# A change to a kernel

A Trainium2 kernel in raw Bass. Each change is traced through the code before it is run; then its result is given, and at the end why.

## The inputs

The reference program's inputs, by name, type and shape:

~~~text
L0_attn_x: float32 [4, 1024, 128]
L0_attn_Wq: float32 [128, 128]
L0_attn_Wk: float32 [128, 128]
L0_attn_Wv: float32 [128, 128]
L0_attn_Wo: float32 [128, 128]
L0_attn_W_down_kv: float32 [128, 32]
L0_attn_W_up_k: float32 [32, 128]
L0_attn_W_up_v: float32 [32, 128]
L0_ffn_w_router: float32 [128, 8]
L0_ffn_fc1_w: float32 [8, 128, 256]
L0_ffn_fc2_w: float32 [8, 128, 128]
L0_ffn_gate_w: float32 [128, 256]
L0_ffn_up_w: float32 [128, 256]
L0_ffn_down_w: float32 [256, 128]
~~~

## The kernel

This version passes the check below. Parts that the changes do not touch are left out, as marked.

~~~python
from contextlib import ExitStack
import numpy as np
import concourse.bass as bass
from concourse import mybir
F32 = mybir.dt.float32
F32R = mybir.dt.float32r
BF16 = mybir.dt.bfloat16
I32 = mybir.dt.int32
U32 = mybir.dt.uint32
ALU = mybir.AluOpType
ACT = mybir.ActivationFunctionType
AX_X = mybir.AxisListType.X
P = 128
HEADS = 16
HD = 8
CLAMP = 10000.0
DECAY_RATE = 0.01 * 0.01
EPS = 1e-5
# ... lines 19 to 25 stand in the diff
    pos = np.arange(S, dtype=np.float64) - S // 2
    rows = np.stack([np.exp(-DECAY_RATE * pos), np.exp(DECAY_RATE * pos)]).astype(np.float32)
    j, i = np.arange(P)[:, None].astype(np.float64), np.arange(P)[None, :].astype(np.float64)
    diag = np.exp(-2 * DECAY_RATE * np.maximum(j - i, 0.0))
# ... lines 30 to 32 left out
    rows_of = [np.tril(np.ones((8, 8)), -1), np.tril(np.ones((GROUP, GROUP)), -1), P * np.arange(GROUP * 4), np.arange(BLOCKS)]
# ... lines 34 to 38 left out
def block_kernel(nc, x, Wq, Wk, Wv, Wo, Wd, Wuk, Wuv, Wr, fc1, fc2, gate_w, up_w, down_w,
                 decay_rows, const_pack, decay_band, out):
    B, S, D = x.shape
    L = Wd.shape[1]
    E, _, F2 = fc1.shape
    F = F2 // 2
    NT = S // P
    HALF = S // 2
    CT = HALF // P
    NCH = B * 2
    QUADS = HEADS // 4
    NQ = NCH * QUADS
    TPC = QUADS * NT
    TILES = NCH * TPC
    NE = E + gate_w.shape[1] // F
    UB = 4
    UNITS = BLOCKS // UB
# ... lines 56 to 59 left out
    for c0, c1, b0, b1 in GROUPS:
# ... lines 61 to 64 left out
    sorted_dram = nc.dram_tensor("sorted_dram", (BLOCKS * P, D), F32, kind="Internal").ap()
    result_dram = nc.dram_tensor("result_dram", (BLOCKS * P, D), F32, kind="Internal").ap()
    expert_dram = nc.dram_tensor("expert_dram", (E, P, 3 * F), F32, kind="Internal").ap()
    raw_dram = nc.dram_tensor("raw_dram", (2, P, S), F32, kind="Internal").ap()
    with ExitStack() as ctx:
        def sb(name, shape, dt=F32):
            return ctx.enter_context(nc.sbuf_tensor(name, shape, dt))
        def sem(name):
            return ctx.enter_context(nc.semaphore(name))
# ... lines 74 to 76 left out
        V = sb("V", [P, 2, NT, HEADS, HD + 1])
# ... lines 78 to 80 left out
        pool_f = sb("pool_f", [P, 2, HALF])
        rows_sb = sb("rows_sb", [P, 2, S])
# ... lines 83 to 104 left out
        testv = sb("testv", [P, 6 * NCH])
        flag = sb("flag", [1, 1], I32)
        small = sb("small", [P, 832])
        onehot = sb("onehot", [P, 2, NCH, CT, E])
        counts = sb("counts", [P, GROUP, CT + 1, E])
        chosen = sb("chosen", [P, CT + 1, E])
        slots = sb("slots", [P, 2, GROUP * CT], U32)
        block_e = sb("block_e", [P, BLOCKS], I32)
        room = sb("room", [P, BLOCKS * E])
# ... lines 114 to 117 left out
        before = cpk[:, 2 * P + 64:3 * P + 64]
# ... lines 119 to 122 left out
            at[0] += n
            return cpk[:, at[0] - n:at[0]]
        before_e, before_c, steps, block_no = const_row(E * E), const_row(GROUP * GROUP), const_row(GROUP * 4), const_row(BLOCKS)
        late = stage[:, :, :, :, :, :].rearrange("p a n m v s -> p (a n m v s)").bitcast(F32)
# ... lines 127 to 134 stand in the diff
        acc = [buf[:, n, :] for buf in (x_tok, xT) for n in range(2)] + [qk[:, n, m, :] for n in range(2) for m in range(2)]
        y_blk = pflat[:, 2 * HALF:4 * HALF].rearrange("p (u s) -> p u s", u=2)
        silu = pflat[:, 4 * HALF:7 * HALF].rearrange("p (u s) -> p u s", u=3)
        hid = pflat[:, 7 * HALF:11 * HALF].rearrange("p (u s) -> p u s", u=4)
# ... lines 139 to 141 left out
        g_qk = kflat[0:HD, 0:4 * S].rearrange("d (k h s) -> d k h s", k=2, h=2)
# ... lines 143 to 146 left out
        g_stat = test[:, 4:8]
        g_part, g_acc, g_out = y_blk[:, 0, :], y_blk[:, 1, :], xT_blk[:, 0, :]
        ps = ctx.enter_context(nc.psum_tensor("ps", [P, 8, HALF], F32))
        bank = [ps[:, n, :] for n in range(8)]
# ... lines 151 to 157 stand in the diff
        first_turned, first_ready, first_kept, first_v_kept = (sem(n) for n in ("first_turned", "first_ready", "first_kept", "first_v_kept"))
        consts_done = sem("consts_done")
        dve_chain, pool_chain = sem("dve_chain"), sem("pool_chain")
        split_by_dve, split_by_pool = sem("split_by_dve"), sem("split_by_pool")
        squared = sem("squared")
        parts_stored = [sem("parts_stored0"), sem("parts_stored1")]
        first_stored = sem("first_stored")
        stack_loaded = [sem("stack_loaded0"), sem("stack_loaded1")]
        scores_ready, diag_done, exp_done, pv_done, o_evacuated = (sem(n) for n in (
            "scores_ready", "diag_done", "exp_done", "pv_done", "o_evacuated"))
# ... lines 168 to 175 stand in the diff
        var_ready, xn_ready = sem("var_ready"), sem("xn_ready")
        gap_ready, gexp_ready = sem("gap_ready"), sem("gexp_ready")
        var2_ready, rstd2_ready, out_ready = sem("var2_ready"), sem("rstd2_ready"), sem("out_ready")
        stored = sem("stored")
        test_ready = sem("test_ready")
        fast_over = sem("fast_over")
        g_x_in, g_band_in, g_raw_out, g_loaded, g_res_in, g_stored = (sem(n) for n in (
            "g_x_in", "g_band_in", "g_raw_out", "g_loaded", "g_res_in", "g_stored"))
        g_pe, g_dve, g_act, g_chain = sem("g_pe"), sem("g_dve"), sem("g_act"), sem("g_chain")
        gp_pe, gp_dve, g_pairs = sem("gp_pe"), sem("gp_dve"), sem("g_pairs_begun")
        gf_pe, gf_dve, gf_act, gf_pool = sem("gf_pe"), sem("gf_dve"), sem("gf_act"), sem("gf_pool")
# ... lines 187 to 190 left out
        for n in range(2 * TILES):
            c, kt = n // 2 // TPC, n // 2 % NT
            crossings.append(crossings[-1] + crossing(c, kt))
        def side_places(c):
            d, p = c - 1, c + 2
            z = 0 if c % 2 else 4
            places = {("xT", p): (0 if c % 2 else 2,), ("o", 4 * d + 3): (z + (1 if c % 2 else 0),),
                      ("q", p): (z + 2, z + 3) if c % 2 else (z + 1, z + 2), ("a", d): (6 if c % 2 else 7,),
                      ("k", p): (z + 8, z + 9), ("wo", d): (z + 10, z + 11), ("o", 4 * c): (z + 13,),
                      ("x", d): (z + 16,), ("norm", p): (z + 17,), ("lg", d): (z + 18, z + 19), ("o", 4 * c + 1): (z + 21,),
                      ("cnt", d): (z + 24,), ("v", p): (z + 25, z + 26), ("o", 4 * c + 2): (z + 27,)}
            if c == 0:
                places.update({("norm", 0): (14,), ("norm", 1): (15,)})
            if c == NCH - 2:
                places["flag", 0] = (12,)
            gone = [n for n in places if n[0] in ("xT", "q", "k", "v") and p >= NCH or n[0] == "norm" and n[1] >= NCH
                    or n[0] in ("a", "wo", "x", "lg", "cnt") and d < 0 or n[0] == "cnt" and d >= GROUP or n[0] == "o" and n[1] < 0]
            for n in gone:
                del places[n]
            return dict(sorted(places.items(), key=lambda item: item[1]))
        def side_names(c):
            return list(side_places(c))
        numbers = {}
        for c in range(NCH):
            for name in side_names(c):
# ... lines 216 to 234 stand in the diff
            if k + 1 < len(work) and work[k + 1][0] == "unit":
                names += [("T",) + work[k + 1]]
            if k < len(work):
                w = work[k]
                for i in range(2 if w[0] == "shared" else 1):
                    names += [("p",) + w + (i,), ("g",) + w + (i,)]
            if k:
                names += [("dn",) + work[k - 1]]
            if k in LAST_STEPS:
                names += [("last", LAST_STEPS[k])]
            return names
        by_engine = {"dve": 0, "act": 0}
        for k in range(len(work) + 1):
            for name in ring_names(k):
                eng = "act" if name[0] in ("T", "p") or name[:2] == ("dn", "unit") else "dve"
                by_engine[eng] += 1
# ... lines 251 to 260 stand in the diff
        pair_no = {w: i for i, w in enumerate(pairs)}
        def pair_user(i):
            return ("dn",) + pairs[i][:-1]
        at = [0]
# ... lines 265 to 273 left out
        weights = [small_tile(CT * 8, 1) for _ in range(NCH - GROUP)]
        stats2 = [small_tile(CT * 6, 1) for _ in range(2)]
        mv2 = [small_tile(CT * 2, 1) for _ in range(NCH)]
        var2, rstd2, shift2, w1, w2 = ([small_tile(CT) for _ in range(NCH)] for _ in range(5))
        assert at[0] <= small.shape[1], at[0]
# ... lines 279 to 283 left out
        def tok(t):
            return slice(t * P, (t + 1) * P)
# ... lines 286 to 289 left out
        def _(sp):
            def load_x(p):
                sp.dma_start(by_tile(x_tok[:, p % 2, :]), x_half[p]).then_inc(x_loaded[p % 2], 16)
            def load_res(d):
                if d >= 2:
                    sp.wait_ge(side_kept, numbers["wo", d - 2])
# ... lines 296 to 310 left out
            for v in range(2):
                sp.dma_start(rows_sb[:, v, :], decay_rows[v:v + 1, :].to_broadcast([P, S])).then_inc(s_rows, 16)
            sp.wait_ge(split_by_pool, 1)
# ... lines 314 to 326 left out
            sp.wait_ge(split_by_pool, 2)
            store_parts(0, 1, parts_stored[1])
            sp.dma_start(expert_dram[:, :, 0:2 * F], fc1).then_inc(experts_joined, 16)
            sp.dma_start(expert_dram[:, :, 2 * F:3 * F], fc2).then_inc(experts_joined, 16)
# ... lines 331 to 336 stand in the diff
                    sp.wait_ge(scores_ready, 2 * NT * (Q + 1))
                    n = (Q + 2) // QUADS
                    if (Q + 2) % QUADS == 0:
                        if n == 1:
# ... lines 341 to 346 left out
                    load_res(c)
                if g == 1 and c + 2 < NCH:
                    for n in range(2):
                        sp.wait_ge(split_by_pool, 2 * c + 3 + n)
# ... lines 351 to 357 stand in the diff
                    sp.dma_start(dn_sb[:, 0:E, :], fc2.rearrange("e i h -> i e h")).then_inc(s_experts, 16)
# ... lines 359 to 392 stand in the diff
            for i, c in enumerate(FINISH_ORDER):
                sp.wait_ge(out_ready, i + 1)
                sp.dma_start(out_half[c], by_tile(acc[c])).then_inc(stored, 16)
            sp.wait_ge(stored, 16 * NCH)
            sp.sem_inc(fast_over, 1)
            sp.wait_ge(side_kept, numbers["flag", 0])
            fits = sp.value_load(flag[0:1, 0:1], min_val=0, max_val=P)
            with sp.If(fits < P):
                sp.dma_start(g_band, decay_band).then_inc(g_band_in, 16)
                for b in range(B):
                    if b:
                        sp.wait_ge(gp_dve, 5 * b)
                    for h in range(2):
                        sp.dma_start(by_tile(g_x[:, h * HALF:(h + 1) * HALF]), x_half[2 * b + h]).then_inc(g_x_in, 16)
# ... lines 407 to 410 left out
                    with sp.Fori(0, HEADS // 2) as p:
                        sp.wait_ge(g_chain, p * (16 * 9) + (b * 8 * 16 * 9 + 1))
                        for n in range(2):
                            sp.dma_start(g_qk[:, n, :, :],
                                         raw_dram[n, bass.ds(p * 2 * HD, 2 * HD), :].rearrange("(h d) s -> d h s", h=2)).then_inc(g_loaded, 16)
# ... lines 416 to 422 left out
                sp.wait_ge(g_stored, 16 * NCH)
        @block.gpsimd
        def _(pool):
# ... lines 426 to 433 left out
            def split(n, p, v):
# ... lines 435 to 439 left out
                rest(nc.gpsimd.tensor_tensor(lo, pool_f[:, v, :], hi.bitcast(F32), ALU.subtract))
            def split_end():
                pool.wait_ge(pool_chain, links[0])
                pool.sem_inc(split_by_pool, 1)
# ... lines 444 to 446 left out
            def squares_of(p):
                if p:
                    pool.wait_ge(side_kept, numbers["norm", p - 1])
# ... lines 450 to 457 left out
            def ln2_power(c):
                i = FINISH_ORDER.index(c)
                pool.wait_ge(var2_ready, i + 1)
                link(nc.gpsimd.tensor_tensor(rstd2[c], var2[c], mhalf, ALU.pow))
                nc.gpsimd.tensor_tensor(shift2[c], mv2[c][:, :, 0], rstd2[c], ALU.mult).then_inc(rstd2_ready, 1)
# ... lines 463 to 474 stand in the diff
                    pool.wait_ge(combined, c - 1)
                for s in range(2):
                    for t in range(CT):
                        pool.wait_ge(ring_ready, fetch_after(c, s * CT + t))
                        pool.indirect_dma_start(out=gathered[:, c % 2, s, tok(t)], out_offset=None, in_=result_dram[0:rows, :],
                                                in_offset=bass.IndirectOffsetOnAxis(ap=slots[:, s, c * CT + t:c * CT + t + 1], axis=0),
                                                bounds_check=rows - 1, oob_is_err=False).then_inc(results_gathered[c % 2], 16)
# ... lines 482 to 490 left out
            split(0, 1, 1)
            split_end()
            squares_of(0)
            squares_of(1)
# ... lines 495 to 507 stand in the diff
                        pool.wait_ge(first_stored, 3 * PARTS)
                    if p == 3:
                        pool.wait_ge(parts_stored[1], PARTS)
                    elif p >= 4:
# ... lines 512 to 515 left out
                    pool.wait_ge(side_kept, numbers["k", p])
                    squares_of(p)
                if d >= 0:
                    ln1_rows(d)
                if p < NCH:
                    split(1, p, 0)
                    split(1, p, 1)
# ... lines 523 to 560 stand in the diff
                pool.wait_ge(fast_over, 1)
                for d in range(NCH):
                    pool.wait_ge(gf_dve, 28 * d + 2)
                    nc.gpsimd.tensor_tensor(rstd, var, mhalf, ALU.pow).then_inc(gf_pool, 1)
# ... lines 565 to 569 left out
        def _(act):
# ... lines 571 to 592 left out
            def exponential(n):
                m, j, s = n // 2, n % 2, n % SLOTS
                if m >= 3 and j == 0:
                    act.wait_ge(pv_done, m - 2)
                if crossing(m // TPC, m % NT):
                    act.wait_ge(diag_done, crossings[n + 1])
                else:
                    act.wait_ge(scores_ready, n + 1)
                nc.scalar.activation(probs[:, m % 3, 2 * j:2 * j + 2, :], ps[:, 2 * s:2 * s + 2, :], ACT.Exp, scale=SCALE).then_inc(exp_done, 1)
# ... lines 602 to 609 left out
            act.wait_ge(pv_done, TILES)
            rows_done = 0
            for name in ring_order:
# ... lines 613 to 618 left out
                act.wait_ge(ring_ready, number)
                if name[0] == "T":
                    nc.scalar.activation(xT_blk[:, name[2] % 2, :], ring_bank(name), ACT.Copy).then_inc(ring_by_act, 1)
                elif name[0] == "p":
                    i = pair_no[name[1:]]
                    if i >= 3:
                        act.wait_ge(ring_by_dve, ring[("g",) + pairs[i - 3]][2])
                    nc.scalar.activation(silu[:, i % 3, :], ring_bank(name), ACT.Silu).then_inc(ring_by_act, 1)
                else:
                    u = name[2]
                    if u >= 2:
                        act.wait_ge(results_stored[u % 2], 16 * (u // 2))
# ... lines 631 to 633 left out
            act.wait_ge(side_kept, numbers["flag", 0])
# ... lines 635 to 647 left out
        def _(pe):
            mm = nc.tensor.matmul
            def turn(dst, src):
                for t in range(CT):
                    last = nc.tensor.transpose(dst[:, tok(t)], src[:, tok(t)], ident)
                return last
# ... lines 654 to 657 left out
            turn(bank[0], x_tok[:, 0, :]).then_inc(first_turned, 1)
            pe.wait_ge(fold_copied, 1)
            mm(bank[3][0:L, 0:P], Wd_sb[:, :], wfold[:, 0, :], start=True, stop=True).then_inc(fold_done, 1)
            pe.wait_ge(x_loaded[1], 16)
            turn(bank[1], x_tok[:, 1, :]).then_inc(first_turned, 1)
            pe.wait_ge(fold_copied, 2)
            for n in range(2):
                mm(bank[4 + n][:, 0:P], wfold[0:L, 1, :], Wu_sb[:, n, :], start=True, stop=True).then_inc(fold_done, 1)
            pe.wait_ge(fold_copied, 4)
            pe.wait_ge(first_kept, 1)
            mm(bank[2], wfold[:, 2, :], xT[:, 0, :], start=True, stop=True).then_inc(first_ready, 1)
            pe.wait_ge(s_wq, 16)
            mm(bank[3], Wq_sb[:, :], xT[:, 0, :], start=True, stop=True).then_inc(first_ready, 1)
            pe.wait_ge(first_kept, 2)
            mm(bank[4], wfold[:, 2, :], xT[:, 1, :], start=True, stop=True).then_inc(first_ready, 1)
            mm(bank[5], Wq_sb[:, :], xT[:, 1, :], start=True, stop=True).then_inc(first_ready, 1)
# ... lines 674 to 678 left out
            def scores(n):
# ... lines 680 to 684 left out
                if n >= SLOTS:
                    pe.wait_ge(exp_done, n - SLOTS + 1)
# ... lines 687 to 694 left out
                last.then_inc(scores_ready, 1)
            def outputs(m):
# ... lines 697 to 701 left out
                pe.wait_ge(exp_done, 2 * m + 2)
# ... lines 703 to 705 left out
                last.then_inc(pv_done, 1)
            count = [0]
            def side(name):
                count[0] += 1
                assert numbers[name] == count[0], name
                if count[0] > 1:
                    pe.wait_ge(side_kept, count[0] - 1)
                return bank[SIDE_BANK]
            def turn_x(p):
                dst = side(("xT", p))
                pe.wait_ge(x_loaded[p % 2], 16 * (p // 2 + 1))
                turn(dst, x_tok[:, p % 2, :]).then_inc(side_ready, 1)
# ... lines 718 to 754 left out
            def test_sum():
                dst = side(("flag", 0))
                pe.wait_ge(test_ready, 1)
                mm(dst[0:1, 0:1], test[:, 2:3], ones, start=True, stop=True).then_inc(side_ready, 1)
            def beside(c, t):
                for name, at_tiles in side_places(c).items():
# ... lines 761 to 771 left out
                    elif what == "a":
                        turn(side(name), a_tok[:, k % 2, :]).then_inc(side_ready, 1)
# ... lines 774 to 780 left out
                    elif what == "x":
                        dst = side(name)
                        pe.wait_ge(xn_ready, k + 1)
                        turn(dst, xn[:, k, :]).then_inc(side_ready, 1)
# ... lines 785 to 798 left out
            for m in range(TILES + 1):
                if m + 1 < TILES:
# ... lines 801 to 804 left out
                if m < TILES:
                    beside(m // TPC, m % TPC)
            assert count[0] == SIDE_TOTAL
            ring_count = [0]
            def place(name):
                ring_count[0] += 1
                assert ring[name][0] == ring_count[0], name
                n = ring_count[0] % BANKS
                if ring_count[0] <= BANKS:
                    if n == OUT_BANK:
                        pe.wait_ge(o_evacuated, NQ)
                    elif n == SIDE_BANK:
                        pe.wait_ge(side_kept, SIDE_TOTAL)
                    else:
                        pe.wait_ge(exp_done, 2 * TILES)
                else:
                    number, eng, k = ring[ring_order[ring_count[0] - 1 - BANKS]]
                    pe.wait_ge(ring_by_act if eng == "act" else ring_by_dve, k)
# ... lines 823 to 838 stand in the diff
                        pe.wait_ge(ring_by_dve, ring["last", "x"][2])
                    last = mm(dst, up_sb[:, e, k * F:(k + 1) * F], xnT[:, c, :], start=True, stop=True)
                last.then_inc(ring_ready, 1)
            def down(w):
                dst = place(("dn",) + w)
                hids = [hid[:, i % 4, :] for i, pair in enumerate(pairs) if pair[:-1] == w]
# ... lines 845 to 851 stand in the diff
                        mm(dst[:, tok(t)], hids[0][:, tok(t)], dn_sb[:, E, :], start=True, stop=False)
                        last = mm(dst[:, tok(t)], hids[1][:, tok(t)], dn_sb[:, E + 1, :], start=False, stop=True)
                last.then_inc(ring_ready, 1)
            def last_step(k):
                what = LAST_STEPS[k]
# ... lines 857 to 859 left out
                elif what == "a":
                    pe.wait_ge(ring_by_dve, ring["last", "o"][2])
                    last = turn(dst, a_tok[:, LAST % 2, :])
                elif what == "wo":
                    pe.wait_ge(ring_by_dve, ring["last", "a"][2])
                    last = out_project(dst)
                elif what == "x":
                    pe.wait_ge(xn_ready, NCH)
                    last = turn(dst, xn[:, LAST, :])
                else:
                    pe.wait_ge(ring_by_dve, ring["last", "x"][2])
                    last = route(dst, LAST)
                last.then_inc(ring_ready, 1)
            pe.wait_ge(s_experts, 5 * 16)
            for k in range(len(work) + 1):
# ... lines 875 to 885 left out
            pe.wait_ge(side_kept, numbers["flag", 0])
            fits = pe.value_load(flag[0:1, 0:1], min_val=0, max_val=P)
            with pe.If(fits < P):
                pe.wait_ge(fast_over, 1)
                for b in range(B):
# ... lines 891 to 922 left out
                    for h in range(2):
                        d = 2 * b + h
                        pe.wait_ge(g_chain, (b + 1) * HEADS * NT * 9 + 1)
                        turn(bank[6], g_a[:, h * HALF:(h + 1) * HALF]).then_inc(gf_pe, 1)
# ... lines 927 to 929 left out
                        turn(bank[6], xn[:, 0, :]).then_inc(gf_pe, 1)
# ... lines 931 to 944 left out
        def _(dve):
# ... lines 946 to 970 left out
            nc.vector.memset(V[:, :, :, :, HD:HD + 1], 1.0).then_inc(first_v_kept, 1)
# ... lines 972 to 991 left out
            def keep(name, dst):
                copy(dst, taken(name)).then_inc(side_kept, 1)
# ... lines 994 to 1048 left out
            def order_counts(c0, c1):
                n = c1 - c0
                totals, off = counts[:, c0:c1, CT, :], chunk_off_all[:, c0:c1, :]
                r = room[:, 0:n * E * n].rearrange("p (c e k) -> p c e k", c=n, e=E)
                earlier = before_c.rearrange("p (c k) -> p c k", c=GROUP)[:, c0:c1, c0:c1]
                link(tt(r, totals.rearrange("p k e -> p e k").unsqueeze(1).to_broadcast([P, n, E, n]),
                        earlier.unsqueeze(2).to_broadcast([P, n, E, n]), ALU.mult))
                link(reduce(off, r, AX_X, ALU.add))
                link(tt(total, off[:, n - 1, :], totals[:, n - 1, :], ALU.add))
            def order_blocks(c0, c1):
                n, off = c1 - c0, chunk_off_all[:, c0:c1, :]
                r = room[:, 0:E * n * 4].rearrange("p (e k) -> p e k", e=E)
                link(tt(r, total.unsqueeze(2).to_broadcast([P, E, n * 4]), steps[:, 0:n * 4].unsqueeze(1).to_broadcast([P, E, n * 4]), ALU.is_gt))
                link(reduce(blocks, r, AX_X, ALU.add))
                r = room[:, 0:E * E].rearrange("p (e k) -> p e k", e=E)
                link(tt(r, blocks.unsqueeze(1).to_broadcast([P, E, E]), before_e.rearrange("p (e k) -> p e k", e=E), ALU.mult))
                link(reduce(first_block, r, AX_X, ALU.add))
                rest(tt(past, first_block, blocks, ALU.add))
                link(stt(off, first_block.unsqueeze(1).to_broadcast([P, n, E]), float(P), off, ALU.mult, ALU.add))
            def order_rows(c0, c1, b0):
                n, off = c1 - c0, chunk_off_all[:, c0:c1, :]
                places = counts[:, c0:c1, 0:CT, :]
                link(tt(places, places, off.unsqueeze(2).to_broadcast([P, n, CT, E]), ALU.add))
                r = room[:, 0:2 * n * CT * E].rearrange("p (s c t e) -> p s c t e", s=2, c=n, t=CT)
                for s in range(2):
                    rest(tt(r[:, s], places, onehot[:, s, c0:c1, :, :], ALU.mult))
                dve.wait_ge(dve_chain, links[0])
                f = f_blocks[:, 0:2 * n * CT]
                link(reduce(f, room[:, 0:2 * n * CT * E].rearrange("p (k e) -> p k e", e=E), AX_X, ALU.add))
                ts(slots[:, :, c0 * CT:c1 * CT], f.rearrange("p (s k) -> p s k", s=2), float(b0 * P), None, ALU.add).then_inc(slots_ready, 1)
            def order_experts(b0, b1):
                n = b1 - b0
                r = room[:, 0:n * E].rearrange("p (k e) -> p k e", e=E)
                link(tt(r, past.unsqueeze(1).to_broadcast([P, n, E]), block_no[:, 0:n].unsqueeze(2).to_broadcast([P, n, E]), ALU.is_le))
                link(reduce(f_blocks[:, 0:n], r, AX_X, ALU.add))
                ts(block_e[:, b0:b1], f_blocks[:, 0:n], float(E - 1), None, ALU.min).then_inc(slots_ready, 1)
            def keep_norms(p):
                b = taken(("norm", p))
                rest(nc.vector.reduce_max(nmax[:, 0, p:p + 1], b[0:64, :], AX_X))
                nc.vector.reduce_sum(nmax[:, 1, p:p + 1], b[0:64, :], AX_X).then_inc(side_kept, 1)
# ... lines 1089 to 1101 left out
            def fix_diagonal(n):
# ... lines 1103 to 1106 left out
                dve.wait_ge(scores_ready, n + 1)
                d = ps[:, 2 * s:2 * s + 2, tok(kt % CT)]
                tt(d, d, diag_fix.unsqueeze(1).to_broadcast([P, 2, P]), ALU.mult).then_inc(diag_done, 1)
            def evacuate(Q):
                dve.wait_ge(pv_done, NT * (Q + 1))
                copy(osb[:, Q % 2, :], bank[OUT_BANK]).then_inc(o_evacuated, 1)
            def take(c, t):
                places = side_places(c) if t else side_places(c - 1) if c else {}
                for name, at_tiles in places.items():
# ... lines 1116 to 1120 left out
                    elif what == "o":
                        normalise(taken(name), k).then_inc(side_kept, 1)
                    elif what == "q":
                        if k < 4:
                            dve.wait_ge(squared, k - 1)
                        else:
                            dve.wait_ge(split_by_pool, 2 * (k - 2))
# ... lines 1128 to 1132 left out
                    elif what == "wo":
                        if k == 0:
                            dve.wait_ge(rows_cleared, 16)
                        add_residual(taken(name), k).then_inc(side_kept, 1)
                        dve.wait_ge(side_kept, numbers[name])
                        statistics(y_pre[:, :], stats, mv, var, var_ready)
                    elif what == "v":
                        keep_values(k, taken(name)).then_inc(side_kept, 1)
# ... lines 1141 to 1144 left out
                    elif what == "lg":
                        keep_logits(taken(name)).then_inc(side_kept, 1)
                        dve.wait_ge(side_kept, numbers[name])
                        route_first().then_inc(gap_ready, 1)
                    elif what == "cnt":
                        b = taken(name)
                        copy(counts[:, k, :, :], b[:, 0:(CT + 1) * E].rearrange("p (t e) -> p t e", e=E)).then_inc(side_kept, 1)
                    else:
                        copy(flag[0:1, 0:1], taken(name)[0:1, 0:1]).then_inc(side_kept, 1)
                d = c - 1
                z = 0 if c % 2 else 4
                if t == 5 and c == NCH - 2:
                    bounds_test()
                if t == z + 21 and d >= 0:
                    route_lanes(d)
                    if d < GROUP:
                        choose(d)
                if t == z + 27 and d >= 0:
                    dve.wait_ge(gexp_ready, d + 1)
                    route_weights(d)
# ... lines 1165 to 1181 stand in the diff
                if m + 1 < TILES:
                    fix_diagonal(2 * m + 2)
                    fix_diagonal(2 * m + 3)
                if m and m % NT == 0:
                    evacuate(m // NT - 1)
                if m < TILES:
                    take(m // TPC, m % TPC)
            assert count[0] == SIDE_TOTAL
            dve.wait_ge(split_by_pool, 2 * NCH - 2)
            dve_count = [0]
            def from_ring(name):
                number, eng, k = ring[name]
                dve_count[0] += 1
                assert (eng, k) == ("dve", dve_count[0]), name
                dve.wait_ge(ring_ready, number)
                return ring_bank(name)
            def hidden(w):
                i = pair_no[w]
                b = from_ring(("g",) + w)
                dve.wait_ge(ring_by_act, ring[("p",) + w][2])
                if i >= 4:
                    dve.wait_ge(ring_ready, ring[pair_user(i - 4)][0])
                tt(hid[:, i % 4, :], silu[:, i % 3, :], b, ALU.mult).then_inc(ring_by_dve, 1)
            def add_down(w):
                b = from_ring(("dn",) + w)
                c = w[1]
                if w[0] == "shared":
                    if c >= GROUP:
                        dve.wait_ge(ring_by_dve, ring["dn", "dense", c, E - 1][2])
                    tt(acc[c], b, xn[:, c, :] if c < GROUP else acc[c], ALU.add).then_inc(ring_by_dve, 1)
                    return
                e = w[2]
                if e:
                    dve.wait_ge(ring_by_dve, ring["dn", "dense", c, e - 1][2])
# ... lines 1216 to 1218 left out
                last.then_inc(ring_by_dve, 1)
            def last_step(k):
                what = LAST_STEPS[k]
                b = from_ring(("last", what))
                if what == "o":
                    normalise(b, NQ - 1).then_inc(ring_by_dve, 1)
                elif what == "a":
                    copy(aT[:, :], b).then_inc(ring_by_dve, 1)
                elif what == "wo":
                    add_residual(b, LAST).then_inc(ring_by_dve, 1)
                    dve.wait_ge(ring_by_dve, ring["last", "wo"][2])
                    statistics(y_pre[:, :], stats, mv, var, var_ready)
                elif what == "x":
                    copy(xnT[:, LAST, :], b).then_inc(ring_by_dve, 1)
                else:
                    keep_logits(b).then_inc(ring_by_dve, 1)
                    dve.wait_ge(ring_by_dve, ring["last", "lg"][2])
                    route_first().then_inc(gap_ready, 1)
                    route_lanes(LAST)
                    dve.wait_ge(gexp_ready, NCH)
                    route_weights(LAST)
                    link(route_dense(LAST, weights[LAST - GROUP]))
            finished = [0]
            def combine(c):
                dve.wait_ge(results_gathered[c % 2], 2 * CT * 16 * (c // 2 + 1))
                dve.wait_ge(ring_by_dve, ring["dn", "shared", c][2])
                for s, w in ((0, w1[c]), (1, w2[c])):
                    for t in range(CT):
                        last = stt(acc[c][:, tok(t)], gathered[:, c % 2, s, tok(t)], w[:, t:t + 1], acc[c][:, tok(t)], ALU.mult, ALU.add)
                    if s == 0:
                        link(last)
                last.then_inc(combined, 1)
                dve.wait_ge(combined, c + 1)
            def ln2_statistics(c):
                assert FINISH_ORDER[finished[0]] == c
                finished[0] += 1
                statistics(acc[c], stats2[finished[0] % 2], mv2[c], var2[c], var2_ready, mv2[c][:, :, 0])
            for k in range(len(work) + 1):
                if k < len(work):
                    for i in range(2 if work[k][0] == "shared" else 1):
                        hidden(work[k] + (i,))
                if k and work[k - 1][0] != "unit":
# ... lines 1261 to 1272 stand in the diff
            fits = dve.value_load(flag[0:1, 0:1], min_val=0, max_val=P)
            with dve.If(fits < P):
                dve.wait_ge(fast_over, 1)
                dve.wait_ge(g_band_in, 16)
                dve.sem_inc(g_chain, 1)
                for b in range(B):
# ... lines 1279 to 1281 left out
                    for h in range(2):
                        copy(g_xT[:, h * HALF:(h + 1) * HALF], bank[h]).then_inc(gp_dve, 1)
# ... lines 1284 to 1350 left out
def kernel(**inputs):
# ... lines 1352 to 1357 left out
    for name, a in [(n, inputs[n]) for n in _INS] + list(consts.items()):
        a = np.ascontiguousarray(a)
        arrays[f"in_{name}"] = a
        args.append(nc.dram_tensor(f"in_{name}", a.shape, mybir.dt.from_np(a.dtype), kind="ExternalInput").ap())
# ... lines 1362 to 1365 left out
~~~

## The check

Each version is built for the chip and then run in the instruction-level simulator with its race detector on. The run must end, and the outputs must be finite and agree with the reference within bounds. A version can fail by a data race, a semaphore race, a deadlock, NaN or inf, wrong values, a read of memory that it has not written, or a refusal by the build. The simulator fills memory that was never written with NaN and refuses most reads of bytes that still belong to an earlier tile.

## Change 1, to the kernel above

~~~diff
--- before.py
+++ after.py
@@ -19,7 +19,7 @@
 SCORE_LIMIT = 40.0
 SUM_LIMIT = 1e16
 NPART = 2
-GROUPS = [(0, 4, 0, 40), (4, 6, 40, 64)]
+GROUPS = [(0, 4, 0, 40), (4, 7, 40, 72)]
 GROUP = GROUPS[-1][1]
 BLOCKS = GROUPS[-1][3]
 def shape_constants(S, D):
@@ -127,8 +127,11 @@
         up_sb = late[:, 0:NE * 2 * F].rearrange("p (e n) -> p e n", e=NE)
         dn_sb = late[:, NE * 2 * F:NE * 3 * F].rearrange("p (e n) -> p e n", e=NE)
         kflat = keys[:, :, :, :, :].rearrange("p u h v s -> p (u h v s)").bitcast(F32)
-        wblk = kflat[:, 0:2 * UB * 3 * F].rearrange("p (u k n) -> p u k n", u=2, k=UB)
-        x_blk = kflat[:, 2 * UB * 3 * F:2 * UB * 3 * F + 2 * HALF].rearrange("p (u s) -> p u s", u=2)
+        AHEAD = 4
+        wblk = [w.rearrange("p (k n) -> p k n", k=UB) for w in (
+            rows_sb[:, :, :].rearrange("p v s -> p (v s)")[:, 0:UB * 3 * F], kflat[:, 0:UB * 3 * F], kflat[:, UB * 3 * F:2 * UB * 3 * F],
+            V[:, :, :, :, :].rearrange("p b t h d -> p (b t h d)")[:, 0:UB * 3 * F])]
+        x_blk = [pool_f[:, 0, :], pool_f[:, 1, :], kflat[:, 2 * UB * 3 * F:2 * UB * 3 * F + HALF], kflat[:, 2 * UB * 3 * F + HALF:2 * UB * 3 * F + 2 * HALF]]
         gathered = queries[:, :, :, :].bitcast(F32)
         pflat = probs[:, :, :, :].rearrange("p a h s -> p (a h s)")
         xT_blk = pflat[:, 0:2 * HALF].rearrange("p (u s) -> p u s", u=2)
@@ -151,7 +154,8 @@
         SLOTS, OUT_BANK, SIDE_BANK, BANKS = 3, 6, 7, 8
         s_pack, s_rows, s_wkv, s_wq, s_wo, s_experts = (sem(n) for n in (
             "pack_loaded", "rows_loaded", "wkv_loaded", "wq_loaded", "wo_wr_loaded", "experts_loaded"))
-        experts_joined, rows_cleared, rows_sent = sem("experts_joined"), sem("rows_cleared"), sem("rows_sent")
+        experts_joined, rows_cleared = sem("experts_joined"), sem("rows_cleared")
+        rows_sent = [sem("rows_sent0"), sem("rows_sent1")]
         x_loaded = [sem("x_loaded0"), sem("x_loaded1")]
         res_loaded = [sem("res_loaded0"), sem("res_loaded1")]
         wkv_added, fold_done, fold_copied = sem("wkv_added"), sem("fold_done"), sem("fold_copied")
@@ -168,8 +172,8 @@
         side_ready, side_kept = sem("side_ready"), sem("side_kept")
         chosen_ready, slots_ready = sem("chosen_ready"), sem("slots_ready")
         ring_ready, ring_by_dve, ring_by_act = sem("ring_ready"), sem("ring_by_dve"), sem("ring_by_act")
-        unit_rows_loaded = [sem("unit_rows_loaded0"), sem("unit_rows_loaded1")]
-        blocks_loaded = [sem("blocks_loaded0"), sem("blocks_loaded1")]
+        unit_rows_loaded = [sem(f"unit_rows_loaded{n}") for n in range(AHEAD)]
+        blocks_loaded = [sem(f"blocks_loaded{n}") for n in range(AHEAD)]
         results_stored = [sem("results_stored0"), sem("results_stored1")]
         results_gathered = [sem("results_gathered0"), sem("results_gathered1")]
         combined = sem("combined")
@@ -216,19 +220,20 @@
                 numbers[name] = len(numbers) + 1
         SIDE_TOTAL = len(numbers)
         LAST = NCH - 1
-        work = [("shared", 0), ("shared", 1), ("unit", 0), ("unit", 1)]
-        for c in range(2, GROUP):
-            work += [("shared", c), ("unit", 2 * c - 2), ("unit", 2 * c - 1)]
-        AFTER_FIRST = len(work)
-        for u in range(2 * GROUP - 2, UNITS, 2):
-            work += [("dense", GROUP, u // 2 - GROUP + 1), ("unit", u), ("unit", u + 1)]
-        work += [("dense", GROUP, e) for e in range(UNITS // 2 - GROUP + 1, E)] + [("shared", GROUP)]
-        work += [("dense", LAST, e) for e in range(E)] + [("shared", LAST)]
-        assert 2 * GROUP - 2 == GROUPS[0][3] // UB
-        LAST_STEPS = {0: "o", 1: "a", 2: "wo", 4: "x", 5: "lg"}
-        COMBINE_AFTER = dict(zip((AFTER_FIRST + 5, AFTER_FIRST + 9, AFTER_FIRST + 14, AFTER_FIRST + 18, AFTER_FIRST + 22, len(work)), range(GROUP)))
-        FINISH_ORDER = [0, 1, 2, 6, 3, 4, 5, 7]
-        ROWS_AT = [AFTER_FIRST + k for k in (9, 14, 18, 18, 22)] + [len(work)] * 3
+        shared_before = {0: 0, 4: 1, 8: 2, 12: 3, 15: 4}
+        work = []
+        for u in range(UNITS):
+            if u in shared_before:
+                work += [("shared", shared_before[u])]
+            work += [("unit", u)]
+        work += [("shared", c) for c in range(len(shared_before), GROUP)]
+        for c in range(GROUP, NCH):
+            work += [("dense", c, e) for e in range(E)] + [("shared", c)]
+        FIRST_UNITS = GROUPS[0][3] // UB
+        LAST_STEPS = {0: "o", 1: "a", 2: "wo", 7: "x", 9: "lg"}
+        COMBINE_AFTER = {17: [0], 20: [1], 23: [2], 25: [3], 30: [4], len(work): [5, 6]}
+        FINISH_ORDER = list(range(NCH))
+        ROWS_AT = [21, 24, 26, 31] + [len(work)] * 4
         ring = {}
         def ring_names(k):
             names = []
@@ -251,10 +256,9 @@
                 ring[name] = (len(ring) + 1, eng, by_engine[eng])
         ring_order = list(ring)
         def fetch_after(c, i):
-            n = ring["dn", "unit", GROUPS[0][3] // UB - 1][0] + (2 * CT * c + i) * 8 // 5
-            k = [k for k, cc in COMBINE_AFTER.items() if cc == c][0]
-            assert n <= (ring[("g",) + work[k] + (0,)] if k < len(work) else ring[("dn",) + work[k - 1]])[0]
-            return n
+            n = ring["dn", "unit", (FIRST_UNITS if c < GROUPS[0][1] else UNITS) - 1][0] + (2 * CT * (c % GROUPS[0][1]) + i) * 3 // 2
+            k = [k for k, cc in COMBINE_AFTER.items() if c in cc][0]
+            return min(n, (ring[("g",) + work[k] + (0,)] if k < len(work) else ring[("dn",) + work[k - 1]])[0])
         def ring_bank(name):
             return bank[ring[name][0] % BANKS]
         pairs = [name[1:] for name in ring_order if name[0] == "p"]
@@ -331,6 +335,22 @@
             sp.wait_ge(consts_done, 3)
             sp.dma_start(sorted_dram.rearrange("(u p r) d -> p u (r d)", p=P, r=UB),
                          y_pre[:, :].unsqueeze(1).to_broadcast([P, UNITS, HALF])).then_inc(rows_cleared, 16)
+            def load_registers(n):
+                for j in range(len(block_reg), min(len(block_reg) + n, BLOCKS)):
+                    block_reg.append(sp.value_load(block_e[0:1, j:j + 1], min_val=0, max_val=E - 1))
+            def load_rows(u):
+                if u >= AHEAD:
+                    sp.wait_ge(ring_ready, ring["T", "unit", u - AHEAD][0])
+                if u == FIRST_UNITS:
+                    sp.wait_ge(rows_sent[1], 2 * (GROUP - GROUPS[0][1]) * CT * 16)
+                sp.dma_start(x_blk[u % AHEAD].rearrange("p (k d) -> p k d", k=UB),
+                             sorted_dram[u * HALF:(u + 1) * HALF, :].rearrange("(k p) d -> p k d", p=P)).then_inc(unit_rows_loaded[u % AHEAD], 16)
+            def load_weights(u):
+                if u >= AHEAD:
+                    sp.wait_ge(ring_ready, ring["dn", "unit", u - AHEAD][0])
+                for k in range(UB):
+                    sp.dma_start(wblk[u % AHEAD][:, k, :], expert_dram[bass.ds(block_reg[u * UB + k], 1), :, :].rearrange("o p n -> (o p) n")).then_inc(blocks_loaded[u % AHEAD], 16)
+            block_reg = []
             for Q in range(NQ):
                 c, g = Q // QUADS, Q % QUADS
                 if Q + 2 < NQ:
@@ -351,7 +371,10 @@
                         store_parts(n, c + 2, parts_stored[c % 2])
                 if g == 2 and c + 4 < NCH:
                     load_x(c + 4)
-                if g == 3 and c == GROUP - 1:
+                if c == NCH - 1:
+                    sp.wait_ge(slots_ready, 2)
+                    load_registers(8)
+                if g == 3 and c == NCH - 3:
                     sp.wait_ge(parts_stored[0], 3 * 2 * PARTS)
                     sp.wait_ge(parts_stored[1], 3 * 2 * PARTS + PARTS)
                     sp.dma_start(up_sb[:, 0:E, :], fc1.rearrange("e h n -> h e n")).then_inc(s_experts, 16)
@@ -359,34 +382,26 @@
                     sp.dma_start(up_sb[:, E:NE, 0:F], gate_w.rearrange("h (j n) -> h j n", j=2)).then_inc(s_experts, 16)
                     sp.dma_start(up_sb[:, E:NE, F:2 * F], up_w.rearrange("h (j n) -> h j n", j=2)).then_inc(s_experts, 16)
                     sp.dma_start(dn_sb[:, E:NE, :], down_w.rearrange("(j i) h -> i j h", j=2)).then_inc(s_experts, 16)
+            sp.wait_ge(rows_sent[0], 2 * GROUPS[0][1] * CT * 16)
+            sp.wait_ge(split_by_pool, 2 * NCH - 2)
+            load_rows(0)
+            load_rows(1)
+            sp.wait_ge(experts_joined, 32)
+            load_weights(0)
+            sp.wait_ge(scores_ready, 2 * TILES)
+            load_weights(1)
+            load_rows(2)
+            load_weights(2)
+            load_rows(3)
+            sp.wait_ge(pv_done, TILES)
+            load_weights(3)
             sp.wait_ge(slots_ready, 4)
-            block_reg = []
-            def load_registers(n):
-                for j in range(len(block_reg), min(len(block_reg) + n, BLOCKS)):
-                    block_reg.append(sp.value_load(block_e[0:1, j:j + 1], min_val=0, max_val=E - 1))
-            load_registers(8 * UB)
-            def load_rows(u):
-                if u >= 2:
-                    sp.wait_ge(ring_ready, ring["T", "unit", u - 2][0])
-                sp.dma_start(x_blk[:, u % 2, :].rearrange("p (k d) -> p k d", k=UB),
-                             sorted_dram[u * HALF:(u + 1) * HALF, :].rearrange("(k p) d -> p k d", p=P)).then_inc(unit_rows_loaded[u % 2], 16)
-            def load_weights(u):
-                if u >= 2:
-                    sp.wait_ge(ring_ready, ring["dn", "unit", u - 2][0])
-                for k in range(UB):
-                    sp.dma_start(wblk[:, u % 2, k, :], expert_dram[bass.ds(block_reg[u * UB + k], 1), :, :].rearrange("o p n -> (o p) n")).then_inc(blocks_loaded[u % 2], 16)
-            sp.wait_ge(experts_joined, 32)
-            sp.wait_ge(scores_ready, 2 * TILES)
-            sp.wait_ge(rows_sent, 2 * GROUP * CT * 16)
-            for u in range(2):
-                load_rows(u)
-                load_weights(u)
             for u in range(UNITS):
-                if u + 2 < UNITS:
-                    load_rows(u + 2)
-                    load_weights(u + 2)
-                if u < 11:
-                    load_registers(3)
+                if u + AHEAD < UNITS:
+                    load_rows(u + AHEAD)
+                    load_weights(u + AHEAD)
+                if u < 10:
+                    load_registers(4)
                 sp.wait_ge(ring_by_act, ring["dn", "unit", u][2])
                 sp.dma_start(result_dram[u * HALF:(u + 1) * HALF, :].rearrange("(k p) d -> p k d", p=P),
                              y_blk[:, u % 2, :].rearrange("p (k d) -> p k d", k=UB)).then_inc(results_stored[u % 2], 16)
@@ -463,12 +478,13 @@
             def gap_power(d):
                 pool.wait_ge(gap_ready, d + 1)
                 nc.gpsimd.tensor_tensor(gexp, ebase, gap, ALU.pow).then_inc(gexp_ready, 1)
-            def send(k, tile):
+            def send(k, begun, n):
                 for s in range(2):
-                    pool.wait_ge(exp_done, 2 * (tile + s))
+                    if n + 2 * s:
+                        pool.wait_ge(begun, n + 2 * s)
                     pool.indirect_dma_start(out=sorted_dram, out_offset=bass.IndirectOffsetOnAxis(ap=slots[:, s, k:k + 1], axis=0),
                                             in_=xn[:, k // CT, tok(k % CT)], in_offset=None,
-                                            bounds_check=BLOCKS * P - 1, oob_is_err=False).then_inc(rows_sent, 16)
+                                            bounds_check=BLOCKS * P - 1, oob_is_err=False).then_inc(rows_sent[int(k >= GROUPS[0][1] * CT)], 16)
             def fetch(c):
                 rows = [b1 * P for c0, c1, b0, b1 in GROUPS if c0 <= c < c1][0]
                 if c >= 2:
@@ -495,13 +511,9 @@
             pool.wait_ge(consts_done, 3)
             for c in range(NCH):
                 d, p = c - 1, c + 2
-                if c == GROUP:
+                if c == NCH - 2:
                     for k in range(6, 14):
-                        send(k, TPC * c + 2 * k - 12)
-                if c == GROUP + 1:
-                    pool.wait_ge(slots_ready, 3)
-                    for k in range(16, 21):
-                        send(k, TPC * c + 2 * k - 30)
+                        send(k, exp_done, 2 * (TPC * c + 2 * k - 12))
                 if p < NCH:
                     pool.wait_ge(side_kept, numbers["q", p])
                     if p < 4:
@@ -523,38 +535,30 @@
                     split_end()
                 if d >= 0:
                     gap_power(d)
-                if c == GROUP - 1:
+                if c == NCH - 3:
                     pool.wait_ge(rows_cleared, 16)
                     pool.wait_ge(slots_ready, 1)
                     for k in range(6):
-                        send(k, TPC * c + 21 + 2 * k)
-                if c == GROUP:
+                        send(k, exp_done, 2 * (TPC * c + 21 + 2 * k))
+                if c == NCH - 2:
                     for k in range(14, 16):
-                        send(k, TPC * c + 2 * k)
-                if c == GROUP + 1:
-                    for k in range(21, 24):
-                        send(k, TPC * c + 2 * k - 20)
+                        send(k, exp_done, 2 * (TPC * c + 2 * k))
+            pool.wait_ge(slots_ready, 3)
+            for k in range(GROUPS[0][1] * CT, GROUP * CT):
+                send(k, ring_ready, 3 * (k - GROUPS[0][1] * CT))
             ln1_rows(LAST)
             gap_power(LAST)
-            first_units = GROUPS[0][3] // UB
             for u in range(2):
-                pool.wait_ge(results_stored[u], 16 * first_units // 2)
+                pool.wait_ge(results_stored[u], 16 * FIRST_UNITS // 2)
             fetch(0)
-            fetch(1)
-            ln2_power(0)
-            fetch(2)
-            ln2_power(1)
-            fetch(3)
-            ln2_power(2)
-            ln2_power(6)
-            for u in range(2):
-                pool.wait_ge(results_stored[u], 16 * UNITS // 2)
-            fetch(4)
-            ln2_power(3)
-            fetch(5)
-            ln2_power(4)
-            ln2_power(5)
-            ln2_power(7)
+            for c in range(1, GROUP):
+                if c == GROUPS[1][0]:
+                    for u in range(2):
+                        pool.wait_ge(results_stored[u], 16 * UNITS // 2)
+                fetch(c)
+                ln2_power(c - 1)
+            ln2_power(GROUP - 1)
+            ln2_power(LAST)
             pool.wait_ge(side_kept, numbers["flag", 0])
             fits = pool.value_load(flag[0:1, 0:1], min_val=0, max_val=P)
             with pool.If(fits < P):
@@ -823,16 +827,16 @@
                 return bank[n]
             def turn_block(u):
                 dst = place(("T", "unit", u))
-                pe.wait_ge(unit_rows_loaded[u % 2], 16 * (u // 2 + 1))
-                turn(dst, x_blk[:, u % 2, :]).then_inc(ring_ready, 1)
+                pe.wait_ge(unit_rows_loaded[u % AHEAD], 16 * (u // AHEAD + 1))
+                turn(dst, x_blk[u % AHEAD]).then_inc(ring_ready, 1)
             def up(w, i, k):
                 dst = place(("pg"[k],) + w + (i,))
                 if w[0] == "unit":
                     u = w[1]
                     pe.wait_ge(ring_by_act, ring["T", "unit", u][2])
-                    pe.wait_ge(blocks_loaded[u % 2], UB * 16 * (u // 2 + 1))
+                    pe.wait_ge(blocks_loaded[u % AHEAD], UB * 16 * (u // AHEAD + 1))
                     for b in range(UB):
-                        last = mm(dst[:, tok(b)], wblk[:, u % 2, b, k * F:(k + 1) * F], xT_blk[:, u % 2, tok(b)], start=True, stop=True)
+                        last = mm(dst[:, tok(b)], wblk[u % AHEAD][:, b, k * F:(k + 1) * F], xT_blk[:, u % 2, tok(b)], start=True, stop=True)
                 else:
                     c, e = (w[1], E + i) if w[0] == "shared" else (w[1], w[2])
                     if c == LAST:
@@ -845,7 +849,7 @@
                 pe.wait_ge(ring_by_dve, ring[("g",) + w + (len(hids) - 1,)][2])
                 for t in range(CT):
                     if w[0] == "unit":
-                        last = mm(dst[:, tok(t)], hids[0][:, tok(t)], wblk[:, w[1] % 2, t, 2 * F:3 * F], start=True, stop=True)
+                        last = mm(dst[:, tok(t)], hids[0][:, tok(t)], wblk[w[1] % AHEAD][:, t, 2 * F:3 * F], start=True, stop=True)
                     elif w[0] == "dense":
                         last = mm(dst[:, tok(t)], hids[0][:, tok(t)], dn_sb[:, w[2], :], start=True, stop=True)
                     else:
@@ -1165,17 +1169,16 @@
                     if d >= GROUP:
                         rest(route_dense(d, weights[d - GROUP]))
                 for c0, c1, b0, b1 in GROUPS:
-                    if c == c1:
-                        if t == 29:
-                            dve.wait_ge(side_kept, numbers["cnt", d])
-                            order_counts(c0, c1)
-                        if t == 30:
-                            order_blocks(c0, c1)
-                    if c == c1 + 1:
-                        if t == 1:
-                            order_rows(c0, c1, b0)
-                        if t == 4:
-                            order_experts(b0, b1)
+                    step = TPC * c + t - (TPC * c1 + (0 if c1 % 2 else 4) + 26)
+                    if step == 0:
+                        dve.wait_ge(side_kept, numbers["cnt", c1 - 1])
+                        order_counts(c0, c1)
+                    if step == 1:
+                        order_blocks(c0, c1)
+                    if step == 3:
+                        order_rows(c0, c1, b0)
+                    if step == 4:
+                        order_experts(b0, b1)
             fix_diagonal(0)
             fix_diagonal(1)
             for m in range(TILES + 1):
@@ -1261,12 +1264,9 @@
                     add_down(work[k - 1])
                 if k in LAST_STEPS:
                     last_step(k)
-                if k and work[k - 1] == ("shared", GROUP):
-                    dve.wait_ge(ring_by_dve, ring["dn", "shared", GROUP][2])
-                    ln2_statistics(GROUP)
-                if k in COMBINE_AFTER:
-                    combine(COMBINE_AFTER[k])
-                    ln2_statistics(COMBINE_AFTER[k])
+                for c in COMBINE_AFTER.get(k, []):
+                    combine(c)
+                    ln2_statistics(c)
             dve.wait_ge(ring_by_dve, ring["dn", "shared", LAST][2])
             ln2_statistics(LAST)
             dve.wait_ge(side_kept, numbers["flag", 0])
~~~

### Trace

1. Hunks in order.
- GROUPS becomes (0,4,0,40),(4,7,40,72), so GROUP is 7 and BLOCKS 72.
- `wblk` and `x_blk` become four slots each, over `rows_sb`, `kflat`, `V` and `pool_f`.
- `rows_sent`, `unit_rows_loaded` and `blocks_loaded` become lists.
- `work`, LAST_STEPS, COMBINE_AFTER, FINISH_ORDER, ROWS_AT and `fetch_after` are rewritten.
- SP moves register loads into the Q loop and starts rows and weights earlier.
- Pool moves the second group's sends after its chunk loop, adds `fetch(6)` and moves `ln2_power(6)` behind it.
- PE indexes modulo AHEAD. DVE's ordering steps move. DVE's combine takes lists.

2. Sizes. CT=4, NT=8, NCH=8, TPC=32, TILES=256, E=8 and F=128 fit the code. UNITS=18 and FIRST_UNITS=10. Three chunks route 3·512·2=3072 rows, 24 blocks plus at most 8 part blocks: 32, which is 72−40. `room` holds 576 columns and `order_rows` needs at most 2·4·4·8=256. `steps` holds 28 and at most 16 are used. One `weights` tile (32 columns) goes, while GROUP- and BLOCKS-sized tiles grow slightly. The SBUF total cannot be formed; growth is some hundreds of bytes.

3. New slots. `UB * 3 * F` is 1536 columns; `rows_sb` has 2·1024 and V has 2·8·16·9=2304. `kflat` still ends at 2·1536+2·512. Each `pool_f` half is 512, one unit. All are fp32.

4. Could `load_rows(0)` or `load_weights(0)` overwrite live `pool_f` or `rows_sb`? SP first runs `sp.wait_ge(split_by_pool, 2 * NCH - 2)`, 14. Two increments before the loop and two each for p=2..7 give 14, the last after split(1,7,·). `split_end` waits for `pool_chain` before incrementing, and Pool waited for `side_kept` of ("k",7), so DVE's production of that input precedes it too. The unprinted readers of `rows_sb` cannot be listed; the printed ones are closed by that chain.

5. Later slots. Slots 1 and 2 lie in `keys`, whose readers are the score matmuls; `sp.wait_ge(scores_ready, 2 * TILES)` precedes them and x slots 2 and 3. V is read by the output matmuls, and `sp.wait_ge(pv_done, TILES)` stands before `load_weights(3)`. Reuse: `load_rows(4)` waits for T of unit 0, `load_weights(4)` for its "dn". PE waits 16·(u//4+1) and 64·(u//4+1), and no fill of a slot starts before the previous fill was consumed. Increments of two fills cannot mix.

6. Ordering steps. For c1=4 step 0 is tile 128+4+26=158 (c=4, t=30); its "cnt" is at 28, so it was taken. Steps 3 and 4 are tiles 161 and 162. For c1=7 they are 250, 251, 253 and 254, below 256, with "cnt" at 24. None falls off the loop. Results that must survive are in `chunk_off_all`, `total`, `past`; `room` is refilled by each step. `route_weights` at z+27 now shares the iteration with `order_blocks`; its body is left out.

7. Registers. Q=28..31 each load 8, giving 32 after slots_ready≥2, all below block 40. After slots_ready≥4 ten trips load 4: 72. At trip u, `load_weights(u+4)` needs register 4u+19, at most 71, and 32+4u exist up to u=10, 72 from then on. The slots wait at c=7 is met by tile 162, so no cycle.

8. First-group sends. k=0..5 run at c=5, 6..13 and 14,15 at c=6, the greatest wait 2·(192+30)+2=446 of 512. They total 16·2·16=512, exactly the `rows_sent[0]` wait. The second group is k=16..27: 12·2·16=384, the `rows_sent[1]` wait before unit 10.

9. Can the late sends deadlock, since `ln1_rows(LAST)` follows them? They need ring_ready up to 33+2=35. Ring lengths after k=0..6 are 6, 11, 16, 20, 23, 29, 33; k=7 brings T 34, p 35, g 36, dn 37, and "x" 38. PE blocks for `xn_ready` only at 38. Units read up to there need only first-group rows, and weights 4 onward need slots_ready 4, given at tile 254. Pool passes, then `gap_power(LAST)` serves k=9.

10. Do late sends race with row loads of units 0..9? Sends use `out=sorted_dram` whole, while SP reads rows below 10·512=5120, and nothing orders the two. The indices decide: `ts(slots..., float(b0 * P), None, ALU.add)` adds 40·128=5120 for the second group. Bytes are disjoint. Rows of unit 10 onward wait for `rows_sent[1]`. Only a detector that counts the whole access pattern as written would object. The Trainium skill does not say how the detector counts. The unchanged kernel's consecutive sends to whole `sorted_dram` have no wait between them, and DMA issue order does not order completion, as the Trainium skill's "DMA: Bandwidth & Descriptors" states. The slice `result_dram[0:rows, :]` in `fetch` leaves some doubt.

11. Combines. `work` has 34 items; u9 ends at k=13, u17 at k=23. `fetch(0)` waits 80 on each parity, satisfied by ten units. `fetch(4)` waits 144, eighteen units. Fetch waits are capped at the ring place that DVE's combine has passed: k=17, 20, 23, 25, 30, then 34. Pool's `fetch(2)` needs combined≥1, from k=17; `fetch(6)` needs 5, and combine(4) at k=30 gives the fifth. Combine(5) precedes combine(6), and `fetch(6)` does not await combine(5).

12. ROWS_AT. At k=21 ACT needs the first power, which follows `fetch(1)`, capped at g of k=20. At 24, 26 and 31 the caps are 23, 25 and 30. Each lies before ACT's stop. FINISH_ORDER 0..7 equals Pool's order of `ln2_power` and DVE's order of statistics. The consuming lines in ACT are left out.

13. Dense work. Only chunk 7 remains, `weights[LAST - GROUP]` is `weights[0]`, filled at "lg" (k=9), and the first dense item is at k=25. Shared 5 and 6 finish (dn at k=24 and 25) before their combines at 34. `send` reads `xn` of chunks 4 to 6; LAST writes only `xn[:, 7, :]`.

14. Weighing: no printed line yields a cycle, stale slot or wrong count. The riskiest new access is the second group's scatter beside first-group loads, closed by the added 5120 and by `sp.wait_ge(rows_sent[1], ...)`. A conservative detector would make it a data race, the main remaining doubt. The forecast is a pass.

Verdict before the run: it passes the check (chance of passing: 66 in 100).

### Result

The version passed the check. It also gave the right result on a Trainium2 chip.

## Why change 1 passed

A near version failed with a semaphore race:

~~~text
SemaphoreRace: Pool (I-1949) increments semaphore 108:rows_sent from 512 to 528 and is not ordered after SP (I-567)'s wait for it >= 512, which can be met by Pool (I-1805) (incremented it to 16), Pool (I-1809) (incremented it to 32), Pool (I-1813) (incremented it to 48), Pool (I-1817) (incremented it to 64), Pool (I-1821) (incremented it to 80), Pool (I-1825) (incremented it to 96), Pool (I-1829) (incremented it to 112), Pool (I-1833) (incremented it to 128), Pool (I-1837) (incremented it to 144), Pool (I-1841) (incremented it to 160), Pool (I-1845) (incremented it to 176), Pool (I-1849) (incremented it to 192), Pool (I-1853) (incremented it to 208), Pool (I-1857) (incremented it to 224), Po [cut]
~~~

From that version to this one:

~~~diff
--- before.py
+++ after.py
@@ -155,5 +155,6 @@
         s_pack, s_rows, s_wkv, s_wq, s_wo, s_experts = (sem(n) for n in (
             "pack_loaded", "rows_loaded", "wkv_loaded", "wq_loaded", "wo_wr_loaded", "experts_loaded"))
-        experts_joined, rows_cleared, rows_sent = sem("experts_joined"), sem("rows_cleared"), sem("rows_sent")
+        experts_joined, rows_cleared = sem("experts_joined"), sem("rows_cleared")
+        rows_sent = [sem("rows_sent0"), sem("rows_sent1")]
         x_loaded = [sem("x_loaded0"), sem("x_loaded1")]
         res_loaded = [sem("res_loaded0"), sem("res_loaded1")]
@@ -342,5 +343,5 @@
                     sp.wait_ge(ring_ready, ring["T", "unit", u - AHEAD][0])
                 if u == FIRST_UNITS:
-                    sp.wait_ge(rows_sent, 2 * GROUP * CT * 16)
+                    sp.wait_ge(rows_sent[1], 2 * (GROUP - GROUPS[0][1]) * CT * 16)
                 sp.dma_start(x_blk[u % AHEAD].rearrange("p (k d) -> p k d", k=UB),
                              sorted_dram[u * HALF:(u + 1) * HALF, :].rearrange("(k p) d -> p k d", p=P)).then_inc(unit_rows_loaded[u % AHEAD], 16)
@@ -382,5 +383,5 @@
                     sp.dma_start(up_sb[:, E:NE, F:2 * F], up_w.rearrange("h (j n) -> h j n", j=2)).then_inc(s_experts, 16)
                     sp.dma_start(dn_sb[:, E:NE, :], down_w.rearrange("(j i) h -> i j h", j=2)).then_inc(s_experts, 16)
-            sp.wait_ge(rows_sent, 2 * GROUPS[0][1] * CT * 16)
+            sp.wait_ge(rows_sent[0], 2 * GROUPS[0][1] * CT * 16)
             sp.wait_ge(split_by_pool, 2 * NCH - 2)
             load_rows(0)
@@ -484,5 +485,5 @@
                     pool.indirect_dma_start(out=sorted_dram, out_offset=bass.IndirectOffsetOnAxis(ap=slots[:, s, k:k + 1], axis=0),
                                             in_=xn[:, k // CT, tok(k % CT)], in_offset=None,
-                                            bounds_check=BLOCKS * P - 1, oob_is_err=False).then_inc(rows_sent, 16)
+                                            bounds_check=BLOCKS * P - 1, oob_is_err=False).then_inc(rows_sent[int(k >= GROUPS[0][1] * CT)], 16)
             def fetch(c):
                 rows = [b1 * P for c0, c1, b0, b1 in GROUPS if c0 <= c < c1][0]
~~~

The riskiest place is the change from one wait on all scatters to two. The first group's 4·4·2 = 32 scatters give 512; the second group's 3·4·2 = 24 give 384. Pool issues the second after `pool.wait_ge(slots_ready, 3)`, which does not follow SP's wait for 512. The first late scatter has no other wait in `send`, since `n + 2 * s` is 0; the later ones wait for `ring_ready` at 2 or more, which follows unit 0's row load and so SP's wait.

With one semaphore, 512 does not say which scatters landed. The message shows this: Pool (I-1949), likely the first late scatter, takes `rows_sent` from 512 to 528 and is not ordered after SP (I-567)'s wait for it >= 512. `rows_sent[int(k >= GROUPS[0][1] * CT)]` keeps the late increments off the counter that SP reads first. `rows_sent[0]` ends at exactly 512, and `rows_sent[1]` at the 384 awaited at `u == FIRST_UNITS`; no increment follows either total.

In the kernel before, the single wait for `2 * GROUP * CT * 16` = 768 covered every scatter. The rule comes from the message and from the Trainium skill's "DMA: Bandwidth & Descriptors": with a shared semaphore, a later DMA's completions can fill an earlier one's count. On a chip the near version could thus load stale rows; not run. The rows themselves stay apart because `float(b0 * P)` puts the second group at 5120 and up.

The trace in hindsight. Step 8 decided it: 512 and 384 are exact, on separate semaphores. It did not ask what one shared counter would allow, which is the near version's fault; step 14 named the address overlap as the main risk instead. Step 10 is false in "have no wait between them": the old `send` ran `pool.wait_ge(exp_done, 2 * (tile + s))` before each scatter; what is missing is a wait on the earlier scatter's completion. Its "nothing orders the two" is too broad: every late scatter but the first waits for `ring_ready` at 2 or more, which follows the row load of unit 0. Step 1 is false in two items: `unit_rows_loaded` and `blocks_loaded` were lists already and only grow to four entries, and `combine` still takes one chunk, while `COMBINE_AFTER` now holds lists. Ring place 38, 34 work items and 72 registers hold when recounted. The pass settles step 10's doubt about the detector and late scatters beside row loads. Step 12 rests on left-out ACT lines; step 4's other readers of `rows_sb` and step 6's `route_weights` body are left out as well.

To carry over. When one wait on all of a set of DMAs is split into an early wait on part of them, check that the remaining DMAs increment another semaphore or are issued only after that wait or after the completion of the DMAs that it counts.
